# A change to a kernel

A Trainium2 kernel in Tile. Each change is traced through the code before it is run; then its result is given, and at the end why.

## The inputs

From the reference program:

~~~python
kernel_name = 'mk_adaln_d2_jaxref_r8_5f5e69'
~~~

The reference program's inputs, by name, type and shape:

~~~text
L0_attn_X: float32 [32, 256, 128]
L0_attn_W_q: float32 [128, 128]
L0_attn_W_k: float32 [128, 128]
L0_attn_W_v: float32 [128, 128]
L0_attn_b_q: float32 [128]
L0_attn_b_k: float32 [128]
L0_attn_b_v: float32 [128]
L0_ffn_w_gate: float32 [352, 128]
L0_ffn_w_up: float32 [352, 128]
L0_ffn_w_down: float32 [128, 352]
L0_c: float32 [32, 128]
L0_wmod: float32 [128, 768]
L1_attn_qkv_kernel: float32 [128, 384]
L1_attn_qkv_bias: float32 [1, 384]
L1_ffn_gate_w: float32 [8, 128]
L1_ffn_w1: float32 [8, 128, 704]
L1_ffn_w2: float32 [8, 704, 128]
L1_ffn_w3: float32 [8, 128, 704]
L1_c: float32 [32, 128]
L1_wmod: float32 [128, 768]
~~~

## The kernel

This version passes the check below. Parts that the changes do not touch are left out, as marked.

~~~python
import math
from collections import deque
from contextlib import ExitStack
import concourse.bass as bass
import concourse.tile as tile
from concourse import mybir
from concourse.masks import make_identity
from concourse._compat import with_exitstack
F32 = mybir.dt.float32
BF16 = mybir.dt.bfloat16
I32 = mybir.dt.int32
U32 = mybir.dt.uint32
AF = mybir.ActivationFunctionType
ALU = mybir.AluOpType
AX = mybir.AxisListType
PSUM = bass.MemoryType.PSUM
P = 128
D = 128
TPG = 4
GT = TPG * P
# ... lines 21 to 26 left out
class Steps:
    def __init__(self):
        self.todo = deque()
        self.n = 0
    def add(self, gen):
        self.todo.append(gen)
    def step(self):
        while self.todo:
            try:
                next(self.todo[0])
                return True
            except StopIteration:
                self.todo.popleft()
        return False
    def drain(self):
        while self.step():
            pass
@with_exitstack
def adaln_two_layers(ctx: ExitStack, tc: tile.TileContext, ins, out: bass.AP):
    nc = tc.nc
    X = ins["L0_attn_X"].flatten_outer_dims()
    NTOK = X.shape[0]
    NG = NTOK // GT
    NB = ins["L0_c"].shape[0]
    HID0 = ins["L0_ffn_w_gate"].shape[0]
    HCH = [(c, min(P, HID0 - c)) for c in range(0, HID0, P)]
# ... lines 53 to 55 left out
    HID1 = ins["L1_ffn_w1"].shape[2]
    NCH = 2 * HID1 // P
    PAIRS = [(a, b) for a in range(ACTIVE) for b in range(a + 1, ACTIVE)]
    NP = len(PAIRS)
    ST = 256
    NTILE = (NTOK + NP * (ST - 1)) // ST
    ROWS = NP * NTOK
    TOKEN, WEIGHT, RES, GATE, ROW = D, D + 1, D + 3, 2 * D + 3, 3 * D + 3
    NONE = 1 << 20
    HEADS, G, C = 16, 16, 8
    HPT = P // HEADS
    NPOS = HEADS * G
    SCALE0 = 1.0 / math.sqrt(D)
    SCALE1 = 1.0 / math.sqrt(2.0 * D)
    const = ctx.enter_context(tc.tile_pool(name="const", bufs=1))
    xpool = ctx.enter_context(tc.tile_pool(name="xres", bufs=1))
    ln = ctx.enter_context(tc.tile_pool(name="ln", bufs=3))
    dram = ctx.enter_context(tc.tile_pool(name="dram", bufs=1, space=bass.MemoryType.DRAM))
    def const_load(name, src, shape):
# ... lines 75 to 80 stand in the diff
    def mod_load(name, src, shape):
        t = mp.tile(shape, F32, tag=name, name=name)
        nc.sync.dma_start(t, src)
        return t
    c_sb = [mod_load(f"c{l}", ins[f"L{l}_c"], [NB, D]) for l in range(2)]
    wmod_sb = [mod_load(f"wmod{l}", ins[f"L{l}_wmod"], [D, 6 * D]) for l in range(2)]
    xg = []
    for g in range(NG):
        xg.append(xpool.tile([P, TPG, D], F32, tag=f"x{g}", name=f"x{g}"))
    def load_x(g):
        nc.sync.dma_start(xg[g], X[g * GT : (g + 1) * GT, :].rearrange("(i p) d -> p i d", p=P))
    load_x(0)
    wq = const_load("wq", ins["L0_attn_W_q"], [D, D])
    wk = const_load("wk", ins["L0_attn_W_k"], [D, D])
    wv = const_load("wv", ins["L0_attn_W_v"], [D, D])
    bq = const_load("bq", ins["L0_attn_b_q"].unsqueeze(1), [D, 1])
    bk = const_load("bk", ins["L0_attn_b_k"].unsqueeze(1), [D, 1])
    bv = const_load("bv", ins["L0_attn_b_v"].partition_broadcast(P), [P, D])
    for g in range(1, NG):
# ... lines 100 to 110 stand in the diff
    empty = mp.tile([P, ROW], F32, tag="empty", name="empty")
    nc.gpsimd.memset(empty, 0.0)
    nc.gpsimd.memset(empty[:, TOKEN : TOKEN + 1].bitcast(I32), NONE)
    for n in range(NP):
        nc.sync.dma_start(
            slots[n * NTOK : n * NTOK + ST, :].rearrange("(p n) c -> p n c", p=P),
            empty.unsqueeze(1).to_broadcast([P, ST // P, ROW]),
        )
    ident = const.tile([P, P], F32, tag="ident", name="ident")
    make_identity(nc, ident)
    mhalf = const.tile([P, TPG], F32, tag="mhalf", name="mhalf")
    nc.gpsimd.memset(mhalf, -0.5)
    modT = []
    for l in range(2):
        sc = mp.tile([NB, D], F32, tag=f"sc{l}", name=f"sc{l}")
        nc.scalar.activation(sc, c_sb[l], AF.Silu)
        pt = mps.tile([P, 512], F32, tag="mps", name=f"mps_t{l}")
        nc.tensor.transpose(pt[:, :NB], sc, ident[:NB, :NB])
        scT = mp.tile([D, NB], F32, tag=f"scT{l}", name=f"scT{l}")
        nc.vector.tensor_copy(scT, pt[:, :NB])
        pm = mps.tile([P, 512], F32, tag="mps", name=f"mps_m{l}")
        for k in range(6):
            nc.tensor.matmul(
                pm[:, k * NB : (k + 1) * NB],
# ... lines 135 to 139 left out
        m = const.tile([D, 6, NB], F32, tag=f"mod{l}", name=f"mod{l}")
        nc.vector.tensor_copy(m.rearrange("p k b -> p (k b)"), pm[:, : 6 * NB])
        for k in (1, 4):
            nc.vector.tensor_scalar_add(m[:, k, :], m[:, k, :], 1.0)
        for k in (2, 5):
            mag = mp.tile([D, NB], F32, tag=f"mag{l}{k}", name=f"mag{l}{k}")
            nc.scalar.activation(mag, m[:, k, :], AF.Abs)
            nc.vector.tensor_scalar_max(mag, mag, 0.25)
            sgn = mp.tile([D, NB], F32, tag=f"sgn{l}{k}", name=f"sgn{l}{k}")
            nc.vector.tensor_scalar(sgn, m[:, k, :], 0.0, 2.0, ALU.is_ge, ALU.mult)
            nc.vector.scalar_tensor_tensor(m[:, k, :], sgn, -1.0, mag, ALU.add, ALU.mult)
# ... lines 151 to 156 stand in the diff
        for i in range(TPG):
            nc.vector.bn_stats(st[:, i, :], x[:, i, :])
            nc.vector.bn_aggr(mv[:, i, :], st[:, i, :])
# ... lines 160 to 169 stand in the diff
        for i in range(TPG):
            nc.tensor.transpose(ps[:, i * P : (i + 1) * P], src(i), ident)
    def modulated(dst, ps, mod, k, g):
        for h in range(2):
            b = 2 * g + h
            nc.scalar.activation(
                dst[:, h * 256 : (h + 1) * 256],
                ps[:, h * 256 : (h + 1) * 256],
                AF.Identity,
                bias=mod[:, k, b : b + 1],
                scale=mod[:, k + 1, b : b + 1],
            )
    def gated(dst, src, mod, k, g):
        for h in range(2):
            b = 2 * g + h
            nc.scalar.activation(
                dst[:, h * 256 : (h + 1) * 256],
                src[:, h * 256 : (h + 1) * 256],
                AF.Copy,
                scale=mod[:, k, b : b + 1],
            )
    def spread(ps, col):
        nc.tensor.transpose(ps, col.to_broadcast([D, P]), ident)
    def run(preps, mains):
        for _ in preps(0):
            pass
        for g in range(len(xg)):
# ... lines 197 to 201 left out
            ahead.drain()
    with ExitStack() as ph:
        sb2 = ph.enter_context(tc.tile_pool(name="a_sb2", bufs=2))
        sb4 = ph.enter_context(tc.tile_pool(name="a_sb4", bufs=4))
        ps = ph.enter_context(tc.tile_pool(name="a_ps", bufs=4, space=PSUM))
        ps_s = ph.enter_context(tc.tile_pool(name="a_ps_s", bufs=2, space=PSUM))
        ps_t = ph.enter_context(tc.tile_pool(name="a_ps_t", bufs=2, space=PSUM))
        made = {}
        def a_prep(g):
            xn = layernorm(g, "a")
            yield
            pt = ps.tile([P, 512], F32, tag="ps", name=f"a_xt{g}")
            transposed(pt, lambda i: xn[:, i, :])
            hT = sb2.tile([D, GT], F32, tag="hT", name=f"a_hT{g}")
            modulated(hT, pt, modT[0], 0, g)
            yield
            pq = ps.tile([P, 512], F32, tag="ps", name=f"a_pq{g}")
            nc.tensor.matmul(pq, lhsT=wq, rhs=hT, start=True, stop=True)
            qT = sb2.tile([D, GT], F32, tag="qT", name=f"a_qT{g}")
            nc.vector.tensor_scalar_add(qT, pq, bq)
            pk = ps.tile([P, 512], F32, tag="ps", name=f"a_pk{g}")
            nc.tensor.matmul(pk, lhsT=wk, rhs=hT, start=True, stop=True)
            kT = sb2.tile([D, GT], F32, tag="kT", name=f"a_kT{g}")
            nc.scalar.activation(kT, pk, AF.Identity, bias=bk)
            yield
            pv = ps.tile([P, TPG, D], F32, tag="ps", name=f"a_pv{g}")
# ... lines 228 to 232 left out
        def a_main(g):
            qT, kT, v = made.pop(g)
            probs = []
# ... lines 236 to 261 left out
            av = ps.tile([P, 512], F32, tag="ps", name=f"a_av{g}")
            for h in range(2):
                pt = ps_t.tile([P, 2, 256], F32, tag="pt", name=f"a_pt{g}_{h}")
# ... lines 265 to 283 left out
            po = ps.tile([P, 512], F32, tag="ps", name=f"a_po{g}")
# ... lines 285 to 288 left out
    with ExitStack() as ph:
        wsb = ph.enter_context(tc.tile_pool(name="b_w", bufs=1))
        sb2 = ph.enter_context(tc.tile_pool(name="b_sb2", bufs=2))
        sb3 = ph.enter_context(tc.tile_pool(name="b_sb3", bufs=3))
        ps = ph.enter_context(tc.tile_pool(name="b_ps", bufs=4, space=PSUM))
        ps_g = ph.enter_context(tc.tile_pool(name="b_ps_g", bufs=2, space=PSUM))
        ps_u = ph.enter_context(tc.tile_pool(name="b_ps_u", bufs=2, space=PSUM))
        def fp4(pool, dst, src, n, p, tag, name):
            F = FP4_BLOCK
# ... lines 298 to 313 left out
        for which in ("gate", "up"):
            t = wsb.tile([D, HID0], F32, tag=f"w{which}T", name=f"w{which}T")
            pw = ps.tile([P, 512], F32, tag="ps", name=f"b_pw{which}")
# ... lines 317 to 328 left out
            pw = ps.tile([P, 512], F32, tag="ps", name=f"b_pwd{ci}")
            nc.tensor.transpose(pw[:cn, :D], wq4[:, c0 : c0 + cn], ident)
            nc.scalar.copy(wdT[:cn, ci, :], pw[:cn, :D])
        made, quantised = {}, {}
        def b_prep(g):
            xn = layernorm(g, "b")
            yield
            bc = ps.tile([P, 2, 2, D], F32, tag="ps", name=f"b_bc{g}")
# ... lines 337 to 339 left out
            hm = sb2.tile([P, TPG, D], F32, tag="hm", name=f"b_hm{g}")
            per_batch = lambda a: a.rearrange("p (b i) d -> p b i d", b=2)
# ... lines 342 to 353 left out
            pt = ps.tile([P, 512], F32, tag="ps", name=f"b_xt{g}")
            transposed(pt, lambda i: hq[:, i, :])
            hT = sb2.tile([D, GT], F32, tag="hT", name=f"b_hT{g}")
            nc.scalar.copy(hT, pt)
            made[g] = hT
        def b_main(g):
            hT = made.pop(g)
            hh = sb2.tile([P, TPG, HID0], F32, tag="hh", name=f"b_hh{g}")
            for i in range(TPG):
                tok = slice(i * P, (i + 1) * P)
# ... lines 364 to 367 left out
                sl = sb3.tile([P, HID0], F32, tag="sl", name=f"b_sl{g}_{i}")
# ... lines 369 to 380 left out
        def b_down(g):
            hq2 = quantised.pop(g)
            hq2T = sb2.tile([P, len(HCH), GT], F32, tag="hq2T", name=f"b_hq2T{g}")
            py = ps.tile([P, 512], F32, tag="ps", name=f"b_py{g}")
            for ci, (c0, cn) in enumerate(HCH):
                pt = ps.tile([P, 512], F32, tag="ps", name=f"b_pt{g}_{ci}")
                transposed(pt[:cn, :], lambda i: hq2[:, i, c0 : c0 + cn])
                nc.scalar.copy(hq2T[:cn, ci, :], pt[:cn, :])
            for ci, (c0, cn) in enumerate(HCH):
                nc.tensor.matmul(
                    py, lhsT=wdT[:cn, ci, :], rhs=hq2T[:cn, ci, :],
                    start=(ci == 0), stop=(ci == len(HCH) - 1),
                )
            oT = sb2.tile([D, GT], F32, tag="oT", name=f"b_oT{g}")
            gated(oT, py, modT[0], 5, g)
            po = ps.tile([P, 512], F32, tag="ps", name=f"b_po{g}")
            transposed(po, lambda i: oT[:, i * P : (i + 1) * P])
            xf = xg[g].rearrange("p i d -> p (i d)")
# ... lines 399 to 404 stand in the diff
        sb2 = ph.enter_context(tc.tile_pool(name="c_sb2", bufs=2))
        sb3 = ph.enter_context(tc.tile_pool(name="c_sb3", bufs=3))
        sb4 = ph.enter_context(tc.tile_pool(name="c_sb4", bufs=4))
        ps = ph.enter_context(tc.tile_pool(name="c_ps", bufs=1, space=PSUM))
        ps_s = ph.enter_context(tc.tile_pool(name="c_ps_s", bufs=3, space=PSUM))
        ps_o = ph.enter_context(tc.tile_pool(name="c_ps_o", bufs=1, space=PSUM))
        wr = dw.tile([NEXP, D], F32, tag="wr", name="wr")
        nc.sync.dma_start(wr, ins["L1_ffn_gate_w"])
        pw = ps.tile([P, 512], F32, tag="ps", name="d_pwr")
        nc.tensor.transpose(pw[:, :NEXP], wr, ident[:NEXP, :NEXP])
# ... lines 415 to 421 stand in the diff
        for n in range(NP):
            nc.gpsimd.memset(nxt[:, n : n + 1], float(n * NTOK))
        before_f = one.tile([P, P], F32, tag="before_f", name="before_f")
        nc.gpsimd.memset(before_f, 1.0)
        nc.gpsimd.affine_select(
            out=before_f, in_=before_f, compare_op=ALU.is_gt, fill=0.0, base=0,
            pattern=[[1, P]], channel_multiplier=-1,
# ... lines 429 to 434 stand in the diff
        R = 8
        NBK = TPG * 4
        NU = TPG * 2
        assert L == 2 * 2 * R and P == G * R == 4 * L
        identb = one.tile([P, P], BF16, tag="identb", name="identb")
        nc.vector.tensor_copy(identb, ident)
        pos = one.tile([P, G, R], F32, tag="pos", name="pos")
        nc.gpsimd.iota(
            pos, pattern=[[1, G], [G, R]], base=0, channel_multiplier=0, allow_small_or_imprecise_dtypes=True
        )
        posf = pos.rearrange("p g r -> p (g r)")
        pw = ps.tile([P, 512], F32, tag="ps", name="c_pos")
        nc.tensor.transpose(pw[:, :P], posf, ident)
        posp = one.tile([P, 1], F32, tag="posp", name="posp")
        nc.vector.tensor_copy(posp, pw[:, 0:1])
        mask_q = one.tile([P, 2, P], BF16, tag="mask_q", name="mask_q")
        mask_k = one.tile([P, 2, P], BF16, tag="mask_k", name="mask_k")
        for m, op in ((mask_q, ALU.is_gt), (mask_k, ALU.is_lt)):
            for j in range(2):
                nc.vector.tensor_scalar(m[:, j, :], posf, posp, MASKED, op, ALU.mult)
        VS = C + 1
        toks = []
        for i in range(2):
            t = one.tile([P, G, 2, L], F32, tag=f"tok{i}", name=f"tok{i}")
            nc.gpsimd.memset(t, 0.0)
            for col in (C, VS + C):
# ... lines 461 to 505 stand in the diff
            s = [ps_s.tile([P, 2, 512], F32, tag="s", name=f"c_s{g}_{n}_{j}") for j in range(2)]
            b0, b1 = 2 * n, 2 * n + 1
            for lane in range(4):
                rows = slice(lane * L, (lane + 1) * L)
                nc.tensor.matmul(
                    s[lane // 2][:, lane % 2, 0:256],
                    lhsT=qT[rows, b1, :], rhs=kT[rows, b0 : b1 + 1, :].rearrange("p b n -> p (b n)"),
                    start=True, stop=False,
                )
            for lane in range(4):
                rows = slice(lane * L, (lane + 1) * L)
                nc.tensor.matmul(
                    s[lane // 2][:, lane % 2, 256:384], lhsT=qT[rows, b0, :], rhs=kT[rows, b0, :],
                    start=False, stop=False,
                )
            for lane in range(4):
                nc.tensor.matmul(
                    s[lane // 2][:, lane % 2, 128:384], lhsT=identb,
                    rhs=mask_q.rearrange("p j n -> p (j n)"), start=False, stop=True,
                )
            for j in range(2):
                nc.vector.tensor_reduce(
                    mx[:, n, 2 * j : 2 * j + 2, :],
# ... lines 529 to 541 stand in the diff
            nc.vector.tensor_copy(mT, pt[: 4 * NBK, :P])
            for lane in range(4):
# ... lines 544 to 550 stand in the diff
                rows = slice(lane * L, (lane + 1) * L)
                nc.tensor.matmul(
                    s[lane // 2][:, lane % 2, 128:384],
                    lhsT=kT[rows, b0, :], rhs=qT[rows, b0 : b1 + 1, :].rearrange("p b n -> p (b n)"),
                    start=True, stop=False,
                )
            for lane in range(4):
                rows = slice(lane * L, (lane + 1) * L)
                nc.tensor.matmul(
                    s[lane // 2][:, lane % 2, 0:128], lhsT=kT[rows, b1, :], rhs=qT[rows, b1, :],
                    start=False, stop=False,
                )
            for lane in range(4):
                nc.tensor.matmul(
                    s[lane // 2][:, lane % 2, 0:256], lhsT=identb,
                    rhs=mask_k.rearrange("p j n -> p (j n)"), start=False, stop=True,
                )
            p = []
            for j in range(2):
                t = sb4.tile([P, 2, 384], F32, tag="p", name=f"c_p{g}_{n}_{j}")
                nc.scalar.activation(t, s[j][:, :, 0:384], AF.Exp, scale=SCALE1)
                p.append(t)
# ... lines 573 to 579 stand in the diff
                outs["po"] = ps_o.tile([P, 512], F32, tag="po", name=f"c_po{g}_{i}")
            po = outs["po"]
            c0 = e * 256
            for lane in range(4):
                rows = slice(lane * L, (lane + 1) * L)
                nc.tensor.matmul(
                    po[rows, c0 : c0 + 256], lhsT=v[:, b0, lane, :], rhs=p[lane // 2][:, lane % 2, 128:384],
                    start=True, stop=False,
                )
            for lane in range(4):
                rows = slice(lane * L, (lane + 1) * L)
                nc.tensor.matmul(
                    po[rows, c0 + 128 : c0 + 256], lhsT=v[:, b1, lane, :], rhs=p[lane // 2][:, lane % 2, 0:128],
                    start=False, stop=True,
                )
            if e == 1:
                if i == 0:
                    outs["o", g] = sb2.tile([P, TPG, G, L], F32, tag="o", name=f"c_o{g}")
                nc.vector.transpose(
# ... lines 599 to 619 stand in the diff
            per_batch = a.rearrange("p (b i) d -> p b i d", b=2)
            nc.vector.tensor_tensor(
# ... lines 622 to 757 stand in the diff
        sb4 = ph.enter_context(tc.tile_pool(name="d_sb4", bufs=4))
        ps = ph.enter_context(tc.tile_pool(name="d_ps", bufs=2, space=PSUM))
        ps_g = ph.enter_context(tc.tile_pool(name="d_ps_g", bufs=2, space=PSUM))
        ps_u = ph.enter_context(tc.tile_pool(name="d_ps_u", bufs=2, space=PSUM))
        ps_y = ph.enter_context(tc.tile_pool(name="d_ps_y", bufs=1, space=PSUM))
        steps = {}
        for k, of in ((0, 0), (1, 1)):
            steps[k] = [PAIRS[n][of] - PAIRS[n - 1][of] for n in range(1, NP)]
        coef = one.tile([1, 4, NP - 1], F32, tag="coef", name="coef")
        for k in range(2):
            for n in range(NP - 1):
                nc.gpsimd.memset(coef[:, 1 + k, n : n + 1], float(steps[k][n]))
        number = one.tile([1, NTILE], F32, tag="number", name="number")
# ... lines 771 to 773 left out
        base = one.tile([1, NP], F32, tag="base", name="base")
        for n in range(NP):
            nc.gpsimd.memset(base[:, n : n + 1], float(n * NTOK - (ST - 1)))
        start = one.tile([1, NP], F32, tag="start", name="start")
        nc.vector.tensor_scalar(start, base, float(ST - 1), None, ALU.add)
        full = one.tile([1, NP], F32, tag="full", name="full")
# ... lines 780 to 810 left out
        toldi = one.tile([1, NTILE, 4], I32, tag="toldi", name="toldi")
        nc.vector.tensor_copy(toldi, told)
        parts = []
        for c in range(NCH):
            lo, hi, here = c * P, (c + 1) * P, []
            while lo < hi:
                e = lo // HID1
                end = min(hi, (e + 1) * HID1)
                here.append((e, lo - c * P, end - c * P, lo == e * HID1, end == (e + 1) * HID1))
                lo = end
            parts.append(here)
        w1d, w3d, w2d = ins["L1_ffn_w1"], ins["L1_ffn_w3"], ins["L1_ffn_w2"].flatten_outer_dims()
        SP = mybir.EngineType.SP
        never = "made on the chip from counts of tokens, within these bounds for any counts"
        def value(n, k, most):
            return nc.values_load(
                toldi[0:1, n, k : k + 1], engines=[SP], min_val=0, max_val=most,
                skip_runtime_bounds_check_because=never,
            )
# ... lines 830 to 836 stand in the diff
            wd = sb2.tile([P, NCH, D], F32, tag="wd", name=f"d_wd{n}")
            ex = [value(n, 1 + k, ACTIVE - 1) for k in range(2)]
            for dst, src in ((wg, w1d), (wu, w3d)):
                for k in range(2):
                    nc.sync.dma_start(
                        dst[:, k * HID1 : (k + 1) * HID1],
                        src[bass.ds(ex[k], 1), :, :].rearrange("e d h -> (e d) h"),
                    )
            for k in range(2):
                lo, end = k * HID1, (k + 1) * HID1
                while lo < end:
                    r0 = lo % P
                    hi = min(end, lo + P - r0) if r0 or end - lo < P else lo + (end - lo) // P * P
                    of = w2d[bass.ds(ex[k] * HID1 + (lo - k * HID1), hi - lo), :]
                    if hi - lo > P:
                        nc.sync.dma_start(wd[:, lo // P : hi // P, :], of.rearrange("(c p) d -> p c d", p=P))
                    else:
                        nc.sync.dma_start(wd[r0 : r0 + hi - lo, lo // P, :], of)
                    lo = hi
            made[n] = sl, wg, wu, wd
        def turn(n):
            sl = made[n][0]
            pt = ps.tile([P, ST], F32, tag="ps", name=f"d_st{n}")
            for b in range(ST // P):
                nc.tensor.transpose(pt[:, b * P : (b + 1) * P], sl[:, b, 0:D], ident)
            hT = sb2.tile([D, ST], F32, tag="sT", name=f"d_sT{n}")
            nc.vector.tensor_copy(hT, pt)
            outs[n] = hT
        def tile_of(n):
            sl, wg, wu, wd = made.pop(n)
            hT = outs.pop(n)
            y = [ps_y.tile([P, ST // P, D], F32, tag=f"y{k}", name=f"d_y{n}_{k}") for k in range(2)]
            def down(cs, h):
# ... lines 870 to 876 left out
            before = None
            for c0 in range(0, NCH, 2):
# ... lines 879 to 895 left out
                before = cs, h
# ... lines 897 to 942 left out
~~~

## The check

Each version is built for the chip and then run in the instruction-level simulator with its race detector on. The run must end, and the outputs must be finite and agree with the reference within bounds. A version can fail by a data race, a semaphore race, a deadlock, NaN or inf, wrong values, a read of memory that it has not written, or a refusal by the build. The simulator fills memory that was never written with NaN and refuses most reads of bytes that still belong to an earlier tile. Tile gives a tile its slot at its first write; tiles of one tag take their slots in the order in which the code first writes them, while other ready work may be reordered; a deadlock over slots is found when the kernel is built. The race detector takes semaphore waits and drains, with what follows from them, as order. Queue order serves between TensorE's matmuls and transposes, except in the row-tile case below; on another engine it does not order a compute instruction's write after an earlier compute instruction's read, whatever the distance. It also counts as data races, when nothing orders them, two engines on one PSUM bank and 32-partition quadrant, reads included; two matmuls from different row tiles of one tiling mode into one bank and quadrant; and two Pool instructions in which different Q7 cores both read or both write the same 16 partitions, the cores being counted from each operand's start partition. A wait on an engine's compute instruction covers its earlier compute instructions. Most reads of SBUF or PSUM bytes last written under another tensor's name are refused, padding included.

## Change 1, to the kernel above

~~~diff
--- before.py
+++ after.py
@@ -75,6 +75,8 @@
         t = const.tile(shape, F32, tag=name, name=name)
         nc.sync.dma_start(t, src)
         return t
+    raw_in = ctx.enter_context(ExitStack())
+    raw = raw_in.enter_context(tc.tile_pool(name="raw", bufs=1))
     mod_in = ctx.enter_context(ExitStack())
     mp = mod_in.enter_context(tc.tile_pool(name="mod", bufs=1))
     mps = mod_in.enter_context(tc.tile_pool(name="modps", bufs=2, space=PSUM))
@@ -100,11 +102,12 @@
         load_x(g)
     ffn_raw = {}
     for which in ("gate", "up"):
-        t = const.tile([P, len(HCH), D], F32, tag=f"wraw{which}", name=f"wraw{which}")
+        t = raw.tile([P, len(HCH), D], F32, tag=f"wraw{which}", name=f"wraw{which}")
         for ci, (c0, cn) in enumerate(HCH):
             nc.sync.dma_start(t[:cn, ci, :], ins[f"L0_ffn_w_{which}"][c0 : c0 + cn, :])
         ffn_raw[which] = t
-    ffn_raw["down"] = const_load("wrawdown", ins["L0_ffn_w_down"], [D, HID0])
+    ffn_raw["down"] = raw.tile([D, HID0], F32, tag="wrawdown", name="wrawdown")
+    nc.sync.dma_start(ffn_raw["down"], ins["L0_ffn_w_down"])
     wqkv = const_load("wqkv", ins["L1_attn_qkv_kernel"], [D, 3 * D])
     bqkv = const_load("bqkv", ins["L1_attn_qkv_bias"][0].partition_broadcast(P), [P, 3 * D])
     slots = dram.tile([ROWS, ROW], F32, name="slots")
@@ -151,6 +154,8 @@
         modT.append(m)
     mod_in.close()
     def layernorm(g, tag):
+        return normalized(g, tag, *moments(g, tag))
+    def moments(g, tag):
         x = xg[g]
         st = ln.tile([P, TPG, 6], F32, tag="st", name=f"st{tag}{g}")
         mv = ln.tile([P, TPG, 2], F32, tag="mv", name=f"mv{tag}{g}")
@@ -160,10 +165,24 @@
         rstd = ln.tile([P, TPG], F32, tag="rstd", name=f"rstd{tag}{g}")
         nc.vector.tensor_scalar_add(rstd, mv[:, :, 1], LN_EPS)
         nc.gpsimd.tensor_tensor(rstd, rstd, mhalf, ALU.pow)
+        return mv, rstd
+    def normalized(g, tag, mv, rstd):
+        x = xg[g]
         xn = ln.tile([P, TPG, D], F32, tag="xn", name=f"xn{tag}{g}")
         for i in range(TPG):
             nc.vector.tensor_scalar(
                 xn[:, i, :], x[:, i, :], mv[:, i, 0:1], rstd[:, i : i + 1], ALU.subtract, ALU.mult
+            )
+        return xn
+    def scaled(g, tag, mv, rstd):
+        x = xg[g]
+        nmean = ln.tile([P, TPG], F32, tag="nmean", name=f"nmean{tag}{g}")
+        nc.gpsimd.tensor_tensor(nmean, mv[:, :, 0], rstd, ALU.mult)
+        nc.gpsimd.tensor_scalar(nmean, nmean, -1.0, None, ALU.mult)
+        xn = ln.tile([P, TPG, D], F32, tag="xn", name=f"xn{tag}{g}")
+        for i in range(TPG):
+            nc.scalar.activation(
+                xn[:, i, :], x[:, i, :], AF.Identity, bias=nmean[:, i : i + 1], scale=rstd[:, i : i + 1]
             )
         return xn
     def transposed(ps, src):
@@ -399,6 +418,7 @@
             nc.vector.tensor_tensor(xf, xf, po, ALU.add)
         run(b_prep, b_main)
         b_down(NG - 1)
+    raw_in.close()
     dw = ctx.enter_context(tc.tile_pool(name="d_w", bufs=1))
     with ExitStack() as ph:
         one = ph.enter_context(tc.tile_pool(name="c_one", bufs=1))
@@ -415,7 +435,9 @@
         wrT = one.tile([D, NEXP], F32, tag="wrT", name="wrT")
         nc.vector.tensor_copy(wrT, pw[:, :NEXP])
         E = ACTIVE
-        later = one.tile([P, TPG, E], F32, tag="later", name="later")
+        BATCHES = [list(range(b, min(b + 3, NG - 1))) for b in range(0, NG - 1, 3)] + [[NG - 1]]
+        NT = max(map(len, BATCHES)) * TPG
+        later = one.tile([P, NT, E], F32, tag="later", name="later")
         for e in range(E):
             nc.gpsimd.memset(later[:, :, e : e + 1], float(E - 1 - e))
         nxt = dw.tile([P, NP], F32, tag="nxt", name="nxt")
@@ -429,6 +451,14 @@
         )
         before_b = one.tile([P, P], BF16, tag="before_b", name="before_b")
         nc.vector.tensor_copy(before_b, before_f)
+        zeros_b = one.tile([P, (NT + 1) * NP], BF16, tag="zeros_b", name="zeros_b")
+        nc.gpsimd.memset(zeros_b, 0.0)
+        gates = dram.tile([NB, D], F32, name="gates")
+        pw = ps.tile([P, 512], F32, tag="ps", name="d_pgate")
+        nc.tensor.transpose(pw[:NB, :D], modT[1][:, 5, :], ident)
+        gateT = one.tile([NB, D], F32, tag="gateT", name="gateT")
+        nc.vector.tensor_copy(gateT, pw[:NB, :D])
+        nc.sync.dma_start(gates[:, :], gateT)
         ones_b = one.tile([P, P], BF16, tag="ones_b", name="ones_b")
         nc.gpsimd.memset(ones_b, 1.0)
         L = 32
@@ -461,45 +491,48 @@
                 nc.gpsimd.memset(t[:, :, 1, col : col + 1], 1.0)
             toks.append(t)
         made, outs = {}, {}
-        def c_prep(g):
-            xn = layernorm(g, "c")
-            yield
+        split = lambda a: a.rearrange("p (g t c) -> p g t c", g=G, t=3)
+        def c_start(g):
+            made[g] = {"mom": moments(g, "c")}
+        def c_norm(g):
+            m = made[g]
+            m["xn"] = scaled(g, "c", *m["mom"])
+        def c_turn(g):
+            m = made[g]
             pt = ps.tile([P, 512], F32, tag="ps", name=f"c_xt{g}")
-            transposed(pt, lambda i: xn[:, i, :])
-            hT = sb2.tile([D, GT], F32, tag="hT", name=f"c_hT{g}")
-            modulated(hT, pt, modT[1], 0, g)
-            yield
-            qkT = sb3.tile([P, 2, NBK, P], F32, tag="qkT", name=f"c_qkT{g}")
-            qT, kT = qkT[:, 0, :, :], qkT[:, 1, :, :]
-            v = sb3.tile([P, NBK, 4, L], F32, tag="v", name=f"c_v{g}")
-            made[g] = qT, kT, v
-            for i in range(TPG):
-                pq = ps.tile([P, 512], F32, tag="ps", name=f"c_pq{g}_{i}")
-                nc.tensor.matmul(
-                    pq[:, : 3 * D], lhsT=hT[:, i * P : (i + 1) * P], rhs=wqkv, start=True, stop=True
-                )
-                split = lambda a: a.rearrange("p (g t c) -> p g t c", g=G, t=3)
-                tok = toks[i % 2]
-                src, bias = split(pq[:, : 3 * D]), split(bqkv)
-                nc.vector.tensor_tensor(tok[:, :, 0, 0:C], src[:, :, 0, :], bias[:, :, 0, :], ALU.add)
-                nc.vector.tensor_tensor(
-                    tok[:, :, 1, 0 : 2 * VS].rearrange("p g (t c) -> p g t c", t=2)[:, :, :, 0:C],
-                    src[:, :, 1:3, :], bias[:, :, 1:3, :], ALU.add,
-                )
-                for t in range(2):
-                    nc.vector.transpose(
-                        qkT[:, t, 4 * i : 4 * (i + 1), :].rearrange("p h (g r) -> p g h r", g=G),
-                        tok[:, :, t, :],
-                    )
-                yield
-                pt = ps.tile([P, 4, P], F32, tag="ps", name=f"c_pv{g}_{i}")
-                for j in range(4):
-                    nc.tensor.transpose(pt[:, j, :], kT[:, 4 * i + j, :], ident)
-                nc.scalar.copy(v[:, 4 * i : 4 * (i + 1), :, :].rearrange("p j l c -> p j (l c)"), pt)
-                yield
+            transposed(pt, lambda i: m["xn"][:, i, :])
+            m["hT"] = sb2.tile([D, GT], F32, tag="hT", name=f"c_hT{g}")
+            modulated(m["hT"], pt, modT[1], 0, g)
+            m["qkT"] = sb3.tile([P, 2, NBK, P], F32, tag="qkT", name=f"c_qkT{g}")
+            m["q"], m["k"] = m["qkT"][:, 0, :, :], m["qkT"][:, 1, :, :]
+            m["v"] = sb3.tile([P, NBK, 4, L], F32, tag="v", name=f"c_v{g}")
+        def c_qkv(g, i):
+            m = made[g]
+            pq = ps.tile([P, 512], F32, tag="ps", name=f"c_pq{g}_{i}")
+            nc.tensor.matmul(
+                pq[:, : 3 * D], lhsT=m["hT"][:, i * P : (i + 1) * P], rhs=wqkv, start=True, stop=True
+            )
+            tok = toks[i % 2]
+            src, bias = split(pq[:, : 3 * D]), split(bqkv)
+            nc.vector.tensor_tensor(tok[:, :, 0, 0:C], src[:, :, 0, :], bias[:, :, 0, :], ALU.add)
+            nc.vector.tensor_tensor(
+                tok[:, :, 1, 0 : 2 * VS].rearrange("p g (t c) -> p g t c", t=2)[:, :, :, 0:C],
+                src[:, :, 1:3, :], bias[:, :, 1:3, :], ALU.add,
+            )
+            for t in range(2):
+                nc.vector.transpose(
+                    m["qkT"][:, t, 4 * i : 4 * (i + 1), :].rearrange("p h (g r) -> p g h r", g=G),
+                    tok[:, :, t, :],
+                )
+        def c_v(g, i):
+            m = made[g]
+            pt = ps.tile([P, 4, P], F32, tag="ps", name=f"c_pv{g}_{i}")
+            for j in range(4):
+                nc.tensor.transpose(pt[:, j, :], m["k"][:, 4 * i + j, :], ident)
+            nc.scalar.copy(m["v"][:, 4 * i : 4 * (i + 1), :, :].rearrange("p j l c -> p j (l c)"), pt)
         def maxima(u):
             g, n = u
-            qT, kT, _ = made[g]
+            qT, kT = made[g]["q"], made[g]["k"]
             if n == 0:
                 outs["mx", g] = sb2.tile([P, NU, 4, 3], F32, tag="mx", name=f"c_mx{g}")
             mx = outs["mx", g]
@@ -529,13 +562,16 @@
                     s[j][:, :, 0:384].rearrange("p l (b n) -> p l b n", n=P),
                     AX.X, ALU.max, negate=True,
                 )
-        def spread_maxima(g):
+        def gather_maxima(g):
             mx = outs.pop(("mx", g))
-            qT = made[g][0]
             m = sb2.tile([P, 4, NU, 2], F32, tag="m", name=f"c_m{g}")
             lanes = mx.rearrange("p n l b -> p l n b")
             nc.vector.tensor_copy(m[:, :, :, 0], lanes[:, :, :, 2])
             nc.vector.tensor_tensor(m[:, :, :, 1], lanes[:, :, :, 0], lanes[:, :, :, 1], ALU.min)
+            outs["m", g] = m
+        def spread_maxima(g):
+            m = outs.pop(("m", g))
+            qT = made[g]["q"]
             pt = ps.tile([P, 512], F32, tag="ps", name=f"c_pm{g}")
             nc.tensor.transpose(pt[: 4 * NBK, :P], m.rearrange("p l n b -> p (l n b)"), ident)
             mT = sb2.tile([4 * NBK, P], F32, tag="mT", name=f"c_mT{g}")
@@ -544,7 +580,7 @@
                 nc.sync.dma_start(qT[lane * L + C : lane * L + C + 1, :, :], mT[lane * NBK : (lane + 1) * NBK, :])
         def probs(u):
             g, n = u
-            qT, kT, _ = made[g]
+            qT, kT = made[g]["q"], made[g]["k"]
             s = [ps_s.tile([P, 2, 512], F32, tag="s", name=f"c_t{g}_{n}_{j}") for j in range(2)]
             b0, b1 = 2 * n, 2 * n + 1
             for lane in range(4):
@@ -573,7 +609,7 @@
             return p
         def values(u, p):
             g, n = u
-            v = made[g][2]
+            v = made[g]["v"]
             i, e = n // 2, n % 2
             b0, b1 = 2 * n, 2 * n + 1
             if e == 0:
@@ -599,21 +635,22 @@
                     outs["o", g][:, i, :, :].rearrange("p g c -> p (g c)"),
                     po.rearrange("p (h g r) -> p g h r", h=4, g=G),
                 )
-        def c_post(g):
+        def c_ratio(g):
             made.pop(g)
             o = outs.pop(("o", g))
             rs = sb2.tile([P, TPG, G], F32, tag="rs", name=f"c_rs{g}")
             nc.vector.reciprocal(rs, o[:, :, :, VS + C])
             a = sb2.tile([P, TPG, D], F32, tag="a", name=f"c_a{g}")
-            yield
             for i in range(TPG):
-                nc.vector.tensor_tensor(
+                nc.gpsimd.tensor_tensor(
                     a[:, i, :].rearrange("p (g c) -> p g c", c=C),
                     o[:, i, :, VS : VS + C],
                     rs[:, i, :].unsqueeze(2).to_broadcast([P, G, C]),
                     ALU.mult,
                 )
-            yield
+            outs["a", g] = a
+        def c_add(g):
+            a = outs.pop(("a", g))
             bc = ps.tile([P, 2, D], F32, tag="ps", name=f"c_bc{g}")
             for h in range(2):
                 spread(bc[:, h, :], modT[1][:, 2, 2 * g + h : 2 * g + h + 1])
@@ -622,136 +659,192 @@
                 per_batch, per_batch, bc.unsqueeze(2).to_broadcast([P, 2, TPG // 2, D]), ALU.mult
             )
             nc.gpsimd.tensor_tensor(xg[g], xg[g], a, ALU.add)
-            yield
-            yield from route(g)
-        def route(g):
-            xn = layernorm(g, "d")
-            rows = sb2.tile([P, TPG, ROW], F32, tag="rows", name=f"d_rows{g}")
+        sb_r = ph.enter_context(tc.tile_pool(name="c_rows", bufs=5))
+        toward, batch_of = {}, {}
+        for groups in BATCHES:
+            for g in groups:
+                batch_of[g] = groups
+        def d_start(g):
+            toward[g] = {"mom": moments(g, "d")}
+            rows = toward[g]["rows"] = sb_r.tile([P, TPG, ROW], F32, tag="rows", name=f"d_rows{g}")
             nc.gpsimd.iota(
                 rows[:, :, TOKEN : TOKEN + 1].bitcast(I32), pattern=[[P, TPG], [0, 1]], base=g * GT,
                 channel_multiplier=1,
             )
             nc.gpsimd.tensor_copy(rows[:, :, RES : RES + D], xg[g])
-            yield
-            bc = ps.tile([P, 2, 2, D], F32, tag="ps", name=f"d_bc{g}")
             for h in range(2):
-                for k in range(2):
-                    spread(bc[:, h, k, :], modT[1][:, 4 - k, 2 * g + h : 2 * g + h + 1])
-            hm = rows[:, :, 0:D]
-            per_batch = lambda a: a.rearrange("p (b i) d -> p b i d", b=2)
-            for k, op in ((0, ALU.mult), (1, ALU.add)):
-                nc.vector.tensor_tensor(
-                    per_batch(hm),
-                    per_batch(xn if k == 0 else hm),
-                    bc[:, :, k, :].unsqueeze(2).to_broadcast([P, 2, TPG // 2, D]),
-                    op,
-                )
-            yield
-            bc = ps.tile([P, 2, D], F32, tag="ps", name=f"d_gb{g}")
-            for h in range(2):
-                spread(bc[:, h, :], modT[1][:, 5, 2 * g + h : 2 * g + h + 1])
-            nc.scalar.copy(
-                per_batch(rows[:, :, GATE : GATE + D]), bc.unsqueeze(2).to_broadcast([P, 2, TPG // 2, D])
-            )
-            yield
+                nc.sync.dma_start(
+                    rows[:, 2 * h : 2 * h + 2, GATE : GATE + D],
+                    gates[2 * g + h : 2 * g + h + 1, :].unsqueeze(1).to_broadcast([P, 2, D]),
+                )
+        def d_norm(g):
+            toward[g]["xn"] = scaled(g, "d", *toward[g]["mom"])
+        def d_turn(g):
+            m = toward[g]
             pt = ps.tile([P, 512], F32, tag="ps", name=f"d_xt{g}")
-            transposed(pt, lambda i: rows[:, i, 0:D])
-            hT = sb2.tile([D, GT], F32, tag="hT", name=f"d_hT{g}")
-            nc.scalar.copy(hT, pt)
-            yield
+            transposed(pt, lambda i: m["xn"][:, i, :])
+            m["hT"] = sb2.tile([D, GT], F32, tag="hT", name=f"d_hT{g}")
+            modulated(m["hT"], pt, modT[1], 3, g)
+        def d_logits(g):
+            m = toward[g]
+            n = batch_of[g].index(g)
+            if n == 0:
+                outs["lg"] = sb2.tile([P, NT, E], F32, tag="lg", name=f"d_lg{g}")
             pl = ps.tile([P, TPG, E], F32, tag="ps", name=f"d_pl{g}")
             for i in range(TPG):
                 nc.tensor.matmul(
-                    pl[:, i, :], lhsT=hT[:, i * P : (i + 1) * P], rhs=wrT[:, :E], start=True, stop=True
-                )
-            small = lambda n, w, t=F32: sb2.tile([P, TPG, w], t, tag=n, name=f"d_{n}{g}")
-            per_token = lambda a: a.to_broadcast([P, TPG, E])
-            mx, pr, z = small("mxr", 1), small("pr", E), small("z", 1)
-            nc.vector.tensor_reduce(mx, pl, AX.X, ALU.max)
-            nc.vector.tensor_tensor(pr, pl, per_token(mx), ALU.subtract)
-            nc.scalar.activation(pr, pr, AF.Exp)
-            yield
+                    pl[:, i, :], lhsT=m["hT"][:, i * P : (i + 1) * P], rhs=wrT[:, :E], start=True, stop=True
+                )
+            m["lg"] = outs["lg"]
+            nc.scalar.copy(outs["lg"][:, n * TPG : (n + 1) * TPG, :], pl)
+        def d_back(g):
+            m = toward[g]
+            pt = ps.tile([P, TPG, D], F32, tag="ps", name=f"d_ht{g}")
+            for i in range(TPG):
+                nc.tensor.transpose(pt[:, i, :], m["hT"][:, i * P : (i + 1) * P], ident)
+            nc.scalar.copy(m["rows"][:, :, 0:D], pt)
+        def small(g, n, w, t=F32):
+            full = sb2.tile([P, NT, w], t, tag=f"r_{n}", name=f"d_{n}{g}")
+            return full[:, : len(batch_of[g]) * TPG, :]
+        def d_probs(g):
+            m = toward[g]
+            nt = len(batch_of[g]) * TPG
+            m["per"] = per = lambda a: a.to_broadcast([P, nt, E])
+            lg = m["lg"][:, :nt, :]
+            mx = small(g, "mx", 1)
+            m["pr"] = small(g, "pr", E)
+            nc.vector.tensor_reduce(mx, lg, AX.X, ALU.max)
+            nc.vector.tensor_tensor(m["pr"], lg, per(mx), ALU.subtract)
+            nc.scalar.activation(m["pr"], m["pr"], AF.Exp)
+        def d_rank(g):
+            m = toward[g]
+            pr, z = m["pr"], small(g, "z", 1)
             nc.vector.tensor_reduce(z, pr, AX.X, ALU.add)
             nc.vector.reciprocal(z, z)
-            nc.vector.tensor_tensor(pr, pr, per_token(z), ALU.mult)
-            rank = small("rank", E)
-            nc.vector.tensor_copy(rank, later)
+            nc.vector.tensor_tensor(pr, pr, m["per"](z), ALU.mult)
+            rank = m["rank"] = small(g, "rank", E)
+            nc.vector.tensor_copy(rank, later[:, : len(batch_of[g]) * TPG, :])
             for d in range(1, E):
-                ge = small(f"ge{d}", E - d)
+                ge = small(g, f"ge{d}", E - d)
                 nc.vector.tensor_tensor(ge, pr[:, :, : E - d], pr[:, :, d:], ALU.is_ge)
                 nc.vector.tensor_tensor(rank[:, :, : E - d], rank[:, :, : E - d], ge, ALU.subtract)
                 nc.vector.tensor_tensor(rank[:, :, d:], rank[:, :, d:], ge, ALU.add)
-            sel = small("sel", E)
-            nc.vector.tensor_scalar(sel, rank, 1.5, None, ALU.is_lt)
-            cw = small("cw", E)
-            nc.vector.tensor_tensor(cw, sel, pr, ALU.mult)
-            tot = small("tot", 1)
+        def d_choose(g):
+            m = toward[g]
+            sel, cw, tot = small(g, "sel", E), small(g, "cw", E), small(g, "tot", 1)
+            nc.vector.tensor_scalar(sel, m["rank"], 1.5, None, ALU.is_lt)
+            nc.vector.tensor_tensor(cw, sel, m["pr"], ALU.mult)
             nc.vector.tensor_reduce(tot, cw, AX.X, ALU.add)
             nc.vector.reciprocal(tot, tot)
-            nc.vector.tensor_tensor(cw, cw, per_token(tot), ALU.mult)
-            yield
-            pair, wa, wb = small("pair", NP), small("wa", NP), small("wb", NP)
+            nc.vector.tensor_tensor(cw, cw, m["per"](tot), ALU.mult)
+            m["sel"], m["cw"] = sel, cw
+        def d_pair(g):
+            m = toward[g]
+            sel, cw, nt = m["sel"], m["cw"], len(batch_of[g]) * TPG
+            pair, wa, wb = small(g, "pair", NP), small(g, "wa", NP), small(g, "wb", NP)
             n = 0
             for e in range(E - 1):
-                m = E - 1 - e
-                to = slice(n, n + m)
-                first = lambda a: a[:, :, e : e + 1].to_broadcast([P, TPG, m])
+                k = E - 1 - e
+                to = slice(n, n + k)
+                first = lambda a: a[:, :, e : e + 1].to_broadcast([P, nt, k])
                 nc.vector.tensor_tensor(pair[:, :, to], sel[:, :, e + 1 :], first(sel), ALU.mult)
                 nc.vector.tensor_tensor(wa[:, :, to], pair[:, :, to], first(cw), ALU.mult)
                 nc.vector.tensor_tensor(wb[:, :, to], pair[:, :, to], cw[:, :, e + 1 :], ALU.mult)
-                n += m
-            for k, w in enumerate((wa, wb)):
-                nc.vector.tensor_reduce(rows[:, :, WEIGHT + k : WEIGHT + k + 1], w, AX.X, ALU.add)
-            pairb = small("pairb", NP, BF16)
-            nc.vector.tensor_copy(pairb, pair)
-            sums = sb2.tile([P, TPG + 1, NP], BF16, tag="sums", name=f"d_sums{g}")
-            nc.vector.memset(sums[:, 0, :], 0.0)
+                n += k
+            m["pairb"] = small(g, "pairb", NP, BF16)
+            nc.vector.tensor_copy(m["pairb"], pair)
+            m["pair"], m["wa"], m["wb"] = pair, wa, wb
+        def d_count(g):
+            m = toward[g]
+            nt = len(batch_of[g]) * TPG
+            w = [small(g, f"w{k}", 1) for k in range(2)]
+            for k, of in enumerate((m["wa"], m["wb"])):
+                nc.vector.tensor_reduce(w[k], of, AX.X, ALU.add)
+                for n, of_g in enumerate(batch_of[g]):
+                    nc.gpsimd.tensor_copy(
+                        toward[of_g]["rows"][:, :, WEIGHT + k : WEIGHT + k + 1], w[k][:, n * TPG : (n + 1) * TPG, :]
+                    )
+            pn = ps.tile([P, NT + 1, NP], F32, tag="ps", name=f"d_pn{g}")
+            pairb = m["pairb"]
+            flat = lambda a: a.rearrange("p i n -> p (i n)")
+            nc.tensor.matmul(flat(pn[:, : nt + 1, :]), lhsT=ones_b, rhs=zeros_b[:, : (nt + 1) * NP], start=True, stop=False)
+            nc.tensor.matmul(flat(pn[:, :nt, :]), lhsT=before_b, rhs=flat(pairb), start=False, stop=False)
+            for i in range(nt):
+                nc.tensor.matmul(
+                    pn[:, i + 1 : nt + 1, :], lhsT=ones_b,
+                    rhs=pairb[:, i : i + 1, :].to_broadcast([P, nt - i, NP]), start=False, stop=(i == nt - 1),
+                )
+            at = m["at"] = sb2.tile([P, NT + 1, NP], F32, tag="at", name=f"d_at{g}")
+            nc.vector.tensor_tensor(
+                at[:, : nt + 1, :], pn[:, : nt + 1, :], nxt.unsqueeze(1).to_broadcast([P, nt + 1, NP]), ALU.add
+            )
+            nc.vector.tensor_copy(nxt, at[:, nt, :])
+        def d_place(g):
+            m = toward[g]
+            groups = batch_of[g]
+            nt = len(groups) * TPG
+            nc.vector.tensor_tensor(m["wa"], m["at"][:, :nt, :], m["pair"], ALU.mult)
+            where = small(g, "where", 1)
+            nc.vector.tensor_reduce(where, m["wa"], AX.X, ALU.add)
+            index = small(g, "index", 1, U32)
+            nc.vector.tensor_copy(index, where)
+            for n, of_g in enumerate(groups):
+                for i in range(TPG):
+                    nc.gpsimd.indirect_dma_start(
+                        slots[:, :], bass.IndirectOffsetOnAxis(ap=index[:, n * TPG + i, :], axis=0),
+                        toward[of_g]["rows"][:, i, :], None,
+                    )
+            for of_g in groups:
+                toward.pop(of_g)
+        LAG = NU + 2
+        beside = [[[], []] for _ in range(NU)]
+        def put(n, k, lead, piece, *more):
+            beside[n][k].append((lead, piece, more))
+        put(0, 0, -1, gather_maxima)
+        put(0, 1, -1, spread_maxima)
+        put(0, 1, 1, c_start)
+        put(1, 0, 1, c_norm)
+        put(1, 1, 1, c_turn)
+        for i in range(TPG):
+            put(2 + i, 0, 1, c_qkv, i)
+            put(3 + i, 1, 1, c_v, i)
+        put(6, 0, -2, c_ratio)
+        put(7, 0, -2, c_add)
+        put(1, 1, -3, d_start)
+        put(2, 1, -3, d_norm)
+        put(6, 0, -3, d_turn)
+        put(7, 0, -3, d_logits)
+        put(7, 1, -3, d_back)
+        for n, k, lead, piece in (
+            (0, 1, -4, d_probs), (1, 0, -4, d_rank), (6, 1, -4, d_choose), (7, 1, -4, d_pair),
+            (1, 0, -5, d_count), (1, 1, -5, d_place),
+        ):
+            put(n, k, lead, lambda g, piece=piece: piece(g) if g == batch_of[g][-1] else None)
+        def pieces(n, k):
+            for lead, piece, more in beside[n % NU][k]:
+                g = n // NU + lead
+                if 0 <= g < NG:
+                    piece(g, *more)
+        with tc.manual_schedule(engines={mybir.EngineType.PE, mybir.EngineType.DVE, mybir.EngineType.Activation}):
+            c_start(0)
+            c_norm(0)
+            c_turn(0)
             for i in range(TPG):
-                nc.vector.tensor_tensor(sums[:, i + 1, :], sums[:, i, :], pairb[:, i, :], ALU.add)
-            pn = ps.tile([P, TPG + 1, NP], F32, tag="ps", name=f"d_pn{g}")
-            flat = lambda a: a.rearrange("p i n -> p (i n)")
-            nc.tensor.matmul(flat(pn), lhsT=ones_b, rhs=flat(sums), start=True, stop=False)
-            nc.tensor.matmul(flat(pn[:, :TPG, :]), lhsT=before_b, rhs=flat(pairb), start=False, stop=True)
-            at = sb2.tile([P, TPG + 1, NP], F32, tag="at", name=f"d_at{g}")
-            nc.vector.tensor_tensor(at, pn, nxt.unsqueeze(1).to_broadcast([P, TPG + 1, NP]), ALU.add)
-            nc.vector.tensor_copy(nxt, at[:, TPG, :])
-            nc.vector.tensor_tensor(wa, at[:, :TPG, :], pair, ALU.mult)
-            where = small("where", 1)
-            nc.vector.tensor_reduce(where, wa, AX.X, ALU.add)
-            index = small("index", 1, U32)
-            nc.vector.tensor_copy(index, where)
-            yield
-            for i in range(TPG):
-                nc.gpsimd.indirect_dma_start(
-                    slots[:, :], bass.IndirectOffsetOnAxis(ap=index[:, i, :], axis=0), rows[:, i, :], None
-                )
-                yield
-        for _ in c_prep(0):
-            pass
-        LAG = NU + 2
-        beside = Steps()
-        units = [(g, n) for g in range(NG) for n in range(NU)]
-        before = None
-        for n in range(len(units) + LAG + 1):
-            if n < len(units):
-                if n % NU == 0:
-                    beside.drain()
-                    if n // NU + 1 < NG:
-                        beside.add(c_prep(n // NU + 1))
-                maxima(units[n])
-                if n % NU == NU - 1:
-                    spread_maxima(n // NU)
-            now = None
-            if LAG <= n < len(units) + LAG:
-                now = units[n - LAG], probs(units[n - LAG])
-            if before is not None:
-                values(*before)
-                if before[0][1] == NU - 1:
-                    beside.add(c_post(before[0][0]))
-            before = now
-            beside.step()
-            beside.step()
-        beside.drain()
+                c_qkv(0, i)
+                c_v(0, i)
+            units = [(g, n) for g in range(NG) for n in range(NU)]
+            before = None
+            for n in range((NG + 5) * NU + 2):
+                if n < len(units):
+                    maxima(units[n])
+                pieces(n, 0)
+                now = None
+                if LAG <= n < len(units) + LAG:
+                    now = units[n - LAG], probs(units[n - LAG])
+                if before is not None:
+                    values(*before)
+                before = now
+                pieces(n, 1)
     with ExitStack() as ph:
         one = ph.enter_context(tc.tile_pool(name="d_one", bufs=1))
         sb2 = ph.enter_context(tc.tile_pool(name="d_sb2", bufs=2))
@@ -830,7 +923,7 @@
         made, outs = {}, {}
         def load(n):
             r = value(n, 0, ROWS - ST)
-            sl = sb2.tile([P, ST // P, ROW], F32, tag="slot", name=f"d_slot{n}")
+            sl = sb4.tile([P, ST // P, ROW], F32, tag="slot", name=f"d_slot{n}")
             nc.sync.dma_start(sl, slots[bass.ds(r, ST), :].rearrange("(b p) c -> p b c", p=P))
             wg = sb2.tile([D, 2 * HID1], F32, tag="wg", name=f"d_wg{n}")
             wu = sb2.tile([D, 2 * HID1], F32, tag="wu", name=f"d_wu{n}")
~~~

### Trace

1. The diff, hunk by hunk.
 - Hunk 1: a `raw` SBUF pool, opened before `mod`.
 - Hunk 2: `wrawgate`, `wrawup` and `wrawdown` move from `const` to `raw`.
 - Hunks 3 and 4: `layernorm` splits into `moments` and `normalized`; `scaled` is new, with tag `nmean`, Pool operations and ScalarE normalisation.
 - Hunk 5: `raw_in.close()` before `dw`.
 - Hunks 6 and 7: `BATCHES`, `NT`, a wider `later`, `zeros_b`, DRAM tile `gates`, `gateT`.
 - Hunks 8 to 12: the C pieces become functions over `made[g]` dicts; `spread_maxima` splits; the ratio multiply moves to Pool.
 - Hunk 13: routing batched by up to three groups, `c_rows` with 5 slots, a `beside` table, and `manual_schedule` for PE, DVE and Activation.
 - Hunk 14: the `slot` tag moves from `sb2` to `sb4`.

2. Pool nesting. `raw` opens, then `mod` and `modps`; `mod_in.close()` comes first, the A and B phases close, then `raw_in.close()`. That is last-in, first-out. Is a raw weight read after the close? The three are FFN layer-0 weights, prepared in the B phase before it. `dw` may take their bytes, and its first tile `wr` is written by its own DMA before its transpose. Closed.

3. `scaled`. It computes `nmean = mean*rstd`, then times -1, then `Identity(rstd*x + nmean)`, which equals `(x-mean)*rstd` up to rounding. All Pool operands are SBUF tiles from partition 0, so each Q7 core stays on its own 16 partitions. Bias and scale are `[P,1]` columns, legal for ScalarE. Tile orders Pool to ScalarE.

4. `gates`. `modT[1][:, 5, :]` is `[D, NB]`; its transpose fills `pw[:NB, :D]`, then `gateT`, then all of `gates` by DMA. The read `gates[2g+h : 2g+h+1, :]` is spread over 128 partitions and 2 tiles as a source, where a step of 0 is allowed. It lands in `rows[:, 2h:2h+2, GATE:GATE+D]`, the same batch rule as the old `per_batch`. The two halves h=0,1 cover all four tiles.

5. Who writes each column of `rows`? 0:D by `d_back`; TOKEN by the iota; WEIGHT and WEIGHT+1 by the copies in `d_count`; RES by the Pool copy; GATE by the DMA. 128+1+2+128+128 = 387 = ROW, so no NaN column reaches the scatter. The bias is now mod 3 and the scale mod 4, where the old code used `4 - k` with k=0 multiplying and k=1 adding: equal. `d_back` transposes `hT` back into `[P,4,D]`, 512 fp32, one bank.

6. Does each piece run after its input? NU=8, LAG=10.
 - `maxima(g,n)` at 8g+n; `gather_maxima(g)` at 8g+8 slot 0, `spread_maxima(g)` slot 1; `probs(g,0)` at 8g+10. In order.
 - `values(g,7)` at 8g+18; `c_ratio(g)` at 8g+22; `c_add(g)` at 8g+23; `d_start(g)` at 8g+25. In order.
 - `c_qkv(g,3)` at 8g-3, `c_v(g,3)` at 8g-2, `maxima(g,0)` at 8g. In order.
 - `d_norm` 8g+26, `d_turn` 8g+30, `d_logits` and `d_back` 8g+31, `d_probs` 8g+32 slot 1. In order.
 - The last `d_place(NG-1)` is at 8(NG+4)+1, inside `range((NG+5)*8+2)`.

7. Slots of `qkT` and `v`, three each. `qkT(g+3)` is first written at 8(g+2)+2 slot 0; the last read of `qkT(g)` is `probs(g,7)` at 8g+17, one trip earlier. `v(g+3)` is first written at 8(g+2)+3; `values(g,7)` reads `v(g)` at 8g+18 = 8(g+2)+2. Both releases come earlier in the program, so the fixed order of PE, DVE and Activation cannot lock.

8. Slots of `rows`, five. For groups 0, 1, 2, `d_place` is at trip 57 slot 1. `d_start` runs at 25, 33, 41, 49, 57 for g=0 to 4: five tiles live. g=5 starts at 65, after the scatters free 0, 1 and 2. For a full batch 3 to 5, place is at 81, while `d_start(7)` at 81 is the fifth of 3 to 7, and 8 would start at 89. The count reaches five and never six.

9. Other rings. `hT`: the C use spans local trips 1 to 5 and the D use 6 to 7, two slots. `xn`: at most two live of three. `lg`: batch 0 is written at 31, 39, 47 and read at 48; the next batch is first written at 55. Batch small tiles live from `d_probs(last)` at 8last+32 to place at 8last+41. With a one-group tail, batches ending at 11, 14, 15 have probs at 120, 144, 152 and place at 129, 153, 161: at most two at a time. `o(g)` is released at 8g+22, before `o(g+2)` at 8g+28. `p` has four slots for two units. `c_ps` has one slot, but each piece fills and reads its tile before the next piece, so the order of issue releases it.

10. PSUM. `c_ps` 1, `c_ps_s` 3×2, `c_ps_o` 1: 8 banks as before. `pn` needs 13·NP fp32; ACTIVE is in a left-out line, and even NP=28 gives 364, under 512.

11. The count matmuls. The zero matmul with `start=True` sets all nt+1 blocks. `before_b` adds the within-tile prefix to blocks 0 to nt-1. For i=0, `ones_b` adds `pairb[0]` to blocks 1..nt; a middle i=5 with nt=12 to 6..12; i=11 to block 12. So block i holds all tiles below i plus the prefix, and block nt the total, which is added to `nxt`. Does the missing `start` on the later ones matter? The Trainium skill's PSUM page says a matmul without the first flag adds where the bit is set, and the zero matmul set every column. Counts are small integers, exact in fp32. All are K=128, one row tile, so queue order serves.

12. Batch lookups. `later[:, :nt, :]`, `pairb` cut to nt and contiguous, `index[:, n*TPG+i, :]` is `[P,1]`. Rows of `of_g` take w columns 4n to 4n+3, matching where `d_logits` placed them. `toward.pop` comes after the batch's last use. Groups stay in token order, so slots within a pair are unchanged and unique.

13. `c_ratio` on Pool: `o`, `rs` and `a` are all SBUF. The following DVE product reads PSUM `bc` as one input and SBUF `a` as the other, so only one PSUM input.

14. Space. In the C phase: qkT 49152, v 24576, rows 30960, o 16384, p 12288, toks 8192, xn 6144, hT and a 8192 give about 156 KB, plus `xg` at 2048 per group and some small constants. NG is 8192 // 512 = 16, so `xg` adds 32768, about 189 KB in all, which leaves about 24 KB of 208 KiB for the small tiles. In the D phase `slot` grows by 2×3096 B while the raw weights are gone. The total cannot be formed there.

15. Weighing. No ordering, slot or coverage fault was found. The riskiest new access is the five-slot `rows` ring held across a batch; it closes because `d_place` at trip 57 precedes `d_start(5)` at 65. What remains uncertain is the space total and the builder's treatment of the fixed order. The forecast is a pass.

Verdict before the run: it passes the check (chance of passing: 84 in 100).

### Result

The version passed the check. It also gave the right result on a Trainium2 chip.

## Why change 1 passed

A near version deadlocked:

~~~text
DeadlockException: Deadlock detected!
Tile d_rows5_7807 (needed by I-7808, InstIota from kernel.py::670) is waiting for a slot of tag 'rows' of pool 'c_rows' (bufs=5); all of that tag's slots are held by d_rows0_5221, d_rows1_5716, d_rows2_6210, d_rows3_6727, d_rows4_7313.
Tile c_pm6_7174 (needed by I-7175, InstMatmult from kernel.py::576) is waiting for a slot of tag 'ps' of pool 'c_ps' (bufs=1); all of that tag's slots are held by d_pn2_7132.
If the tiles on a line above must be live at the same time, raise bufs= for their tag or give some of them another tag.
  line 1033, in kernel: with _tile.TileContext(nc) as tc:
~~~

From that version to this one:

~~~diff
--- before.py
+++ after.py
@@ -775,15 +775,14 @@
                     rhs=pairb[:, i : i + 1, :].to_broadcast([P, nt - i, NP]), start=False, stop=(i == nt - 1),
                 )
-            m["pn"] = pn
+            at = m["at"] = sb2.tile([P, NT + 1, NP], F32, tag="at", name=f"d_at{g}")
+            nc.vector.tensor_tensor(
+                at[:, : nt + 1, :], pn[:, : nt + 1, :], nxt.unsqueeze(1).to_broadcast([P, nt + 1, NP]), ALU.add
+            )
+            nc.vector.tensor_copy(nxt, at[:, nt, :])
         def d_place(g):
             m = toward[g]
             groups = batch_of[g]
             nt = len(groups) * TPG
-            at = sb2.tile([P, NT + 1, NP], F32, tag="at", name=f"d_at{g}")
-            nc.vector.tensor_tensor(
-                at[:, : nt + 1, :], m["pn"][:, : nt + 1, :], nxt.unsqueeze(1).to_broadcast([P, nt + 1, NP]), ALU.add
-            )
-            nc.vector.tensor_copy(nxt, at[:, nt, :])
-            nc.vector.tensor_tensor(m["wa"], at[:, :nt, :], m["pair"], ALU.mult)
+            nc.vector.tensor_tensor(m["wa"], m["at"][:, :nt, :], m["pair"], ALU.mult)
             where = small(g, "where", 1)
             nc.vector.tensor_reduce(where, m["wa"], AX.X, ALU.add)
@@ -819,5 +818,5 @@
         for n, k, lead, piece in (
             (0, 1, -4, d_probs), (1, 0, -4, d_rank), (6, 1, -4, d_choose), (7, 1, -4, d_pair),
-            (0, 0, -5, d_count), (1, 0, -5, d_place),
+            (1, 0, -5, d_count), (1, 1, -5, d_place),
         ):
             put(n, k, lead, lambda g, piece=piece: piece(g) if g == batch_of[g][-1] else None)
~~~

The easiest break is the single slot of tag `ps` in `c_ps`, declared `bufs=1`. Every C and routing piece that uses a `ps` tile shares it, while `manual_schedule` fixes PE, DVE and Activation order.

`d_count` fills `pn` and empties it in the same piece: `nc.vector.tensor_tensor(at[:, : nt + 1, :], pn[:, : nt + 1, :], ...)`. No other piece needs `ps` between fill and last read.

The near version ran `d_count` at `(0, 0, -5)` and left that read to `d_place` at `(1, 0, -5)`. For batch 0 to 2 those are trips 56 and 57. Trip 56, slot 1, runs `spread_maxima(6)`, which needs `c_pm6`. The message says it waits on the slot held by `d_pn2`. The DVE copy into `mT` precedes the releasing read in the fixed order, so neither can proceed. This ordering comes from the code; the slot and its holder come from the message.

The message's `rows` line likely follows from this: groups 0 to 4 hold all five slots, and `d_place` for 0 to 2 never runs to free them. In the passing version it runs at trip 57, slot 1, just after `d_start(4)`, and `d_start(5)` comes at 65. So five slots suffice.

The trace in hindsight. The forecast was right. Step 9 decided it: "each piece fills and reads its tile before the next piece" is what keeps the one-slot `c_ps` free, and the near version broke it. Step 15 ranked the `rows` ring as riskiest; step 8's trips for it (57, 65, 81) recount correctly, but the near version's message, read with the order in its code, points to the `c_ps` cycle as the root. The result settles that the build found the space and accepted the fixed order. The chip run, not the simulator pass, settles the result on the chip.

To carry over. When pieces share a `bufs=1` PSUM tag under `manual_schedule`, check that each tile's last read is issued before any other piece first writes a tile of that tag, especially where a fill and its read sit in different pieces.
